# A change to a kernel

A Trainium2 kernel in raw Bass. Each change is traced through the code before it is run; then its result is given, and at the end why.

## The inputs

From the reference program:

~~~python
kernel_name = 'mk_metaformer_d4_conv_nhwc128_r4_2532b5'
~~~

The reference program's inputs, by name, type and shape:

~~~text
x: float32 [1, 128, 128, 32]
L0_conv_ln_in_w: float32 [32]
L0_conv_ln_in_b: float32 [32]
L0_conv_Wga: float32 [32, 32]
L0_conv_bga: float32 [32]
L0_conv_Wla: float32 [32, 32]
L0_conv_bla: float32 [32]
L0_conv_Wgb: float32 [32, 32]
L0_conv_bgb: float32 [32]
L0_conv_Wlb: float32 [32, 32]
L0_conv_blb: float32 [32]
L0_conv_ln_o_w: float32 [32]
L0_conv_ln_o_b: float32 [32]
L0_conv_Wgo: float32 [32, 32]
L0_conv_bgo: float32 [32]
L0_conv_Wlo: float32 [32, 32]
L0_conv_blo: float32 [32]
L0_ffn_gate_w: float32 [16, 32]
L0_ffn_gate_b: float32 [16]
L0_ffn_weight1: float32 [16, 33, 128]
L0_ffn_weight2: float32 [16, 129, 32]
L1_conv_mask: float32 [1, 128, 128]
L1_conv_w_ap: float32 [32, 32]
L1_conv_b_ap: float32 [32]
L1_conv_w_ag: float32 [32, 32]
L1_conv_b_ag: float32 [32]
L1_conv_w_bp: float32 [32, 32]
L1_conv_b_bp: float32 [32]
L1_conv_w_bg: float32 [32, 32]
L1_conv_b_bg: float32 [32]
L1_conv_w_g: float32 [32, 32]
L1_conv_b_g: float32 [32]
L1_conv_w_z: float32 [32, 32]
L1_conv_b_z: float32 [32]
L1_conv_ln_in_w: float32 [32]
L1_conv_ln_in_b: float32 [32]
L1_conv_ln_out_w: float32 [32]
L1_conv_ln_out_b: float32 [32]
L1_ffn_W: float32 [32, 32]
L1_ffn_V: float32 [32, 32]
L1_ffn_gamma: float32 [32]
L1_ffn_beta: float32 [32]
L2_conv_W: float32 [9, 32, 32]
L2_ffn_W: float32 [32, 32]
L2_ffn_V: float32 [32, 32]
L2_ffn_gamma: float32 [32]
L2_ffn_beta: float32 [32]
L3_conv_norm_g: float32 [32]
L3_conv_norm_b: float32 [32]
L3_conv_w1: float32 [32, 64]
L3_conv_b1: float32 [64]
L3_conv_w2: float32 [32, 64]
L3_conv_b2: float32 [64]
L3_conv_wg: float32 [32, 32]
L3_conv_bg: float32 [32]
L3_conv_onorm_g: float32 [32]
L3_conv_onorm_b: float32 [32]
L3_conv_wo: float32 [32, 32]
L3_conv_bo: float32 [32]
L3_ffn_router_w: float32 [32, 8]
L3_ffn_router_b: float32 [8]
L3_ffn_expert_w: float32 [8, 32, 32]
L3_ffn_expert_b: float32 [8, 32]
~~~

## The kernel

This version passes the check below. Parts that the changes do not touch are left out, as marked.

~~~python
from contextlib import ExitStack
import concourse.bass as bass
from concourse import mybir
from concourse.alu_op_type import AluOpType as ALU
F32 = mybir.dt.float32
I32 = mybir.dt.int32
BF16 = mybir.dt.bfloat16
ACT = mybir.ActivationFunctionType
AX = mybir.AxisListType
N = 128
C = 32
G, S = 4, 32
NC = N * C
GC = G * C
BANK = 512
# ... lines 16 to 18 left out
SQ = S // Q
E0, K0, H0 = 16, 8, 128
SEG = N // E0
SEGI = N // SEG
SEGT = SEGI * N
E3 = 8
SLOTS = 4
# ... lines 26 to 32 stand in the diff
NCH = NC // CHUNK
NS = NCH // STREAMS
NCH_N = N // CHUNK
NS_N = NCH_N // STREAMS
STREAM_ORDER = ((0, 1), (1, 0))
ROWCH = N // CHUNK
ROWS_S = ROWCH // STREAMS
GENERAL_ROUNDS = G * NCH - 1
GENERAL_SCANS = ROWCH - 1
# ... lines 42 to 48 stand in the diff
FAR = 1.0e30
FIXED_TOL = 2.0 ** -22
SCAN_TOL = 2.0 * FIXED_TOL
PAR = {}
_at = 0
for _name, _count in (
    [(f"{l}_w", 160) for l in ("L0", "L1", "L3")] + [(f"{l}_wo", 32) for l in ("L0", "L1", "L3")]
    + [(f"{l}_{v}", 1) for l in ("L0", "L1", "L3") for v in ("lnw", "lnb", "low", "lob")]
    + [("gate", E0), ("gate_b", 1), ("conv", TAPS * C)]
    + [(f"{l}_{v}", n) for l in ("R1", "R2") for v, n in (("W", C), ("VT", C), ("gamma", 1), ("beta", 1))]
# ... lines 59 to 72 left out
        self.name, self.s, self.at = name, {}, {}
# ... lines 74 to 80 left out
def build(nc, x_d, par_d, row_d, mask_d, w1_d, w2_d, w2l_d, out_d):
    with ExitStack() as ctx:
        def sb(name, shape, dt=F32):
            return ctx.enter_context(nc.sbuf_tensor(name, shape, dt))
# ... lines 85 to 87 left out
        XC = sb("x_cols", [N, NC])
# ... lines 89 to 91 left out
        AB = sb("ab", [N, 2 * NC])
# ... lines 93 to 95 left out
        TMP = sb("tmp", [N, 2, 2 * BANK])
        par = sb("par", [GC, NPAR])
        row = sb("row", [1, NROW])
        mask = sb("mask", [N, N])
        stats = sb("stats", [N, 4, N])
        moments = sb("moments", [N, Q, SQ * G, 3])
        ident = sb("ident", [N, N])
        d32 = sb("d32", [N, C])
        d16 = sb("d16", [N, E0])
        e16 = sb("e16", [E0, SEG, E0])
# ... lines 106 to 111 stand in the diff
        shift = sb("shift", [N, N])
        eps = sb("eps", [N, 4])
        onesf = sb("onesf", [1, N])
        warm_out = sb("warm_out", [1, 32])
        wp = {l: sb(f"wp_{l}", [GC, 2, 5 * C]) for l in TRIS}
        wo = {l: sb(f"wo_{l}", [GC, 2, GC]) for l in TRIS}
        bo = {l: sb(f"bo_{l}", [N, C]) for l in TRIS}
# ... lines 119 to 122 left out
        gate_cent = sb("gate_cent", [GC, E0])
        fold = sb("fold", [GC, GC])
        gw = sb("gw", [GC, 2, N])
        PSUM = ctx.enter_context(nc.psum_tensor("psum", [N, 8 * BANK], F32))
        def bank(b, cols=BANK, n=1):
            return PSUM[:, b * BANK:b * BANK + (n - 1) * BANK + cols]
        def blocks(t):
            return t[:, 0:NC].rearrange("p (g s c) -> p g s c", g=G, s=S)
        def pcol(name, rows=GC):
            a, n = PAR[name]
            return par[0:rows, a:a + n]
# ... lines 134 to 142 left out
        const_dve = sem("const_dve")
        const_act = sem("const_act")
        X_LOADED = [[(x_in[q * LOADS // Q], 16 * G)] for q in range(Q)]
        families = {
            "norm": "moments:8 std:8 rstd:8 centred:8 z:8",
            "scale": "moments:8 std:8 rstd:8 z:8",
            "turn": "zt_ps:8 zt:8",
            "weights": "w_half:4 w_dve:4 w_pe:1",
            "ones": "one:8",
# ... lines 152 to 158 stand in the diff
        def stage(name, kinds, own="", src=None, dst=None, scratch=None, eps=0, e2=0.0):
            L = Stage(name, src, dst, scratch, eps, e2)
            for kind in kinds.split():
                if kind not in shared:
                    shared[kind] = [0, {}]
                    for word in families[kind].split():
                        shared[kind][1][word.split(":")[0]] = sem(f"{kind}_{word.split(':')[0]}")
                before, sems = shared[kind]
                shared[kind][0] += 1
                for word in families[kind].split():
                    key, n = word.split(":")
                    L.s[key], L.at[key] = sems[key], before * int(n)
            for key in own.split():
                L.s[key], L.at[key] = sem(f"{name}_{key}"), 0
# ... lines 173 to 177 left out
        f0 = stage("F0", "scale turn", "w_gate w_dve lg_ps lg_act pad best top neg cand_ps cand fin mk_ps mk sel exp esum tot_ps tot w wt_ps"
                   " wt_act wt_dve pool_ps pl plt_ps plt h_ps h o_ps outm_ps outm y_ps done", src=XC, eps=1, e2=0.0)
        t1 = stage("L1", "norm weights ones tri", src=XC, scratch=XR, eps=0, e2=EPS)
        r1 = stage("R1", "scale turn rec", "g_ps g_y0 g_y1 g_edge_ps g_edge g_turned", src=XC, eps=1, e2=0.0)
        v1 = stage("V1", "turn_x", src=XC, dst=XR)
        sc = stage("SC", "norm turn", "pads w_dve w_pool conv row0 row1 kept size chk chk_ps flag g_conv g_row0 g_row1 g_turned"
                   " y_ps done", src=XR, eps=2, e2=0.0)
        v2 = stage("V2", "turn_x", src=XR, dst=XC)
        r2 = stage("R2", "scale turn rec", "g_ps g_y0 g_y1 g_edge_ps g_edge g_turned", src=XC, eps=1, e2=0.0)
        t3 = stage("L3", "norm weights ones tri", src=XC, scratch=XR, eps=0, e2=EPS)
        f3 = stage("F3", "norm ones turn", "w_dve w_pe rank hot rt_ps top diff sg e_ps e_mul e_half e_last e_quart e_sum done", src=XC, eps=1, e2=0.0)
# ... lines 189 to 193 left out
        t1.ready = [[(f0.s["done"], min(2 * (q % 4) + 2 + SEGI * (q // 4), SEGI // 2))] for q in range(Q)]
        r1.ready = x_chunks(t1)
        v1.ready = x_done(r1)
        sc.ready = [turned(v1)] * Q
        v2.ready = x_done(sc)
        r2.ready = [turned(v2)] * Q
        t3.ready = x_chunks(r2)
        f3.ready = x_chunks(t3)
        for L in (t0, t1, t3, f3):
            L.function = ACT.Sigmoid
        f0.function = ACT.Exp
        f0.outputs_of, r1.outputs_of = t0, t1
        t3.banks_free = x_done(r2)
# ... lines 207 to 219 left out
        def ln_dve_step(dve, L, u):
            X4 = by_block(L.src) if L is sc else blocks(L.src).rearrange("p g s c -> p s g c")
            Z4 = by_block(Z)
            STD, RSTD = ln_parts()
            q, before = u, u - 1
# ... lines 225 to 232 left out
            if 0 <= before < Q:
                r, c = slice(SQ * before, SQ * u), last_channel(L)
                dve.wait_ge(L.s["std"], L.at["std"] + before + 1)
                dve.reciprocal(RSTD[:, before], STD[:, before]).then_inc(L.s["rstd"], 1)
                if "centred" not in L.s:
                    return
                dve.wait_ge(L.s["moments"], L.at["moments"] + before + 1)
# ... lines 240 to 242 left out
        def ln_act_step(act, L, u):
            STD, _ = ln_parts()
# ... lines 245 to 260 left out
        def ln_pool_step(pool, L, u):
            q = u - 1
            if 0 <= q < Q:
# ... lines 264 to 272 left out
                _, RSTD = ln_parts()
                pool.tensor_tensor(Z4[:, r, :, 0:c], values[:, r, :, 0:c],
                                   RSTD[:, q].unsqueeze(3).to_broadcast([N, SQ, G, c]), ALU.mult).then_inc(L.s["z"], 1)
# ... lines 276 to 293 left out
        def turn_pe(pe, L, b, src, ps="zt_ps", act="zt_act", dve="zt_dve"):
# ... lines 295 to 299 left out
        def turn_copy(eng, L, b, dst, done, ps="zt_ps"):
# ... lines 301 to 339 left out
        def consts_dve(dve):
            dve.wait_ge(const_pool, POOL_CONSTS)
            i3 = ident[:, :]
            dve.tensor_reduce(d32[:, :], i3.rearrange("p (g c) -> p c g", g=G), AX.X, ALU.add).then_inc(const_dve, 1)
            dve.tensor_reduce(m4[:, :], i3.rearrange("p (g c) -> p g c", g=G), AX.X, ALU.add).then_inc(const_dve, 1)
            dve.tensor_reduce(d16[:, :], i3.rearrange("p (s e) -> p e s", e=E0), AX.X, ALU.add).then_inc(const_dve, 1)
            dve.tensor_reduce(m8[:, :], i3.rearrange("p (s e) -> p s e", e=E0), AX.X, ALU.add).then_inc(const_dve, 1)
            dve.wait_ge(const_dve, 4)
            g_c = [N, G, C]
            dve.tensor_scalar(cent[:, :].rearrange("p (g c) -> p g c", g=G), m4[:, :].unsqueeze(2).to_broadcast(g_c),
                              -1.0 / C, None, ALU.mult).then_inc(const_dve, 1)
            dve.wait_ge(const_dve, 5)
            dve.tensor_tensor(cent[:, :], cent[:, :], ident[:, :], ALU.add).then_inc(const_dve, 1)
            dve.tensor_scalar(same32[:, :, :], d32[:, :].unsqueeze(1).to_broadcast(g_c), 1.0 / G, None, ALU.mult)\
                .then_inc(const_dve, 1)
            dve.tensor_copy(same16[:, :, :], d16[:, :].unsqueeze(1).to_broadcast([N, SEG, E0])).then_inc(const_dve, 1)
            dve.tensor_copy(e16[:, :, :], d16[0:E0, :].unsqueeze(1).to_broadcast([E0, SEG, E0])).then_inc(const_dve, 1)
            dve.tensor_scalar(fold[:, :].rearrange("p (g c) -> p g c", g=G), m4[:, :].unsqueeze(2).to_broadcast(g_c),
                              d32[:, C - 1:C], -1.0, ALU.mult, ALU.mult).then_inc(const_dve, 1)
# ... lines 359 to 364 stand in the diff
                pe.matmul(out, lnb_at, w0, start=False, stop=False)
            return pe.matmul(out, last[0:1, :, :], b, start=False, stop=True)
        def by_groups(w, k):
            shape = [GC, k, G, C]
            return w.rearrange("p (k c) -> p k c", k=k).unsqueeze(2).to_broadcast(shape), \
                m4[:, :].unsqueeze(1).unsqueeze(3).to_broadcast(shape)
        TRI_W = 4
        def tri_weights1_dve(dve, L):
            l, sm = L.name, L.s["w_half"]
# ... lines 374 to 377 left out
            dve.wait_ge(sm, L.at["w_half"] + 2)
            dve.tensor_tensor(wotmp[l][:, 0:GC].rearrange("p (g c) -> p g c", g=G),
                              wotmp[l][:, GC:].unsqueeze(1).to_broadcast([GC, G, C]),
                              m4[:, :].unsqueeze(2).to_broadcast([GC, G, C]), ALU.mult).then_inc(sm, 1)
        def tri_weights2_dve(dve, L):
            l, sm = L.name, L.s["w_dve"]
            dve.wait_ge(L.s["w_pe"], L.at["w_pe"] + 1)
            dve.wait_ge(const_dve, DVE_CONSTS)
            dve.tensor_tensor(wp[l][:, :, :], bank(L.wbank)[:, 0:5 * C].unsqueeze(1).to_broadcast([GC, 2, 5 * C]),
                              m2[:, :].unsqueeze(2).to_broadcast([GC, 2, 5 * C]), ALU.mult).then_inc(sm, 1)
# ... lines 388 to 390 left out
            if L is t0:
                dve.tensor_copy(gate_cent[:, :], bank(L.wbank)[:, 320:320 + E0]).then_inc(f0.s["w_gate"], 1)
        def tri_weights_pe(pe, L):
            l = L.name
            pe.wait_ge(const_dve, DVE_CONSTS)
            pe.wait_ge(L.s["w_half"], L.at["w_half"] + TRI_W)
            pe.matmul(bank(L.wbank)[:, 160:192], pcol(f"{l}_lob", C).to_broadcast([C, N]), pcol(f"{l}_wo", C),
# ... lines 398 to 400 left out
            if L is t0:
                pe.matmul(bank(L.wbank)[:, 320:320 + E0], cent[:, :], pcol("gate"), start=True, stop=True)
            fold_biases(pe, bank(L.wbank)[:, 0:5 * C], scaled[l][:, :], prow(f"{l}_b"), lnb_at[l][:, :], pcol(f"{l}_w", C))\
                .then_inc(L.s["w_pe"], 1)
# ... lines 405 to 412 left out
        def tri_pe(pe, L):
            l = L.name
            def project(s):
# ... lines 416 to 418 left out
                for h in range(2):
                    rows = slice(h * HALF_ROWS, (h + 1) * HALF_ROWS)
# ... lines 421 to 424 left out
            for b in range(S // 4):
                turn_z_pe(pe, L, b)
                if b == ahead:
                    pe.wait_ge(L.s["w_dve"], L.at["w_dve"] + TRI_W)
# ... lines 429 to 450 left out
            def out_project(b):
# ... lines 452 to 454 left out
                for k in range(4):
                    for h in range(2):
                        rows = slice(h * HALF_ROWS, (h + 1) * HALF_ROWS)
# ... lines 458 to 482 left out
        def tri_act(act, L, after):
            for s in range(S):
                act.wait_ge(L.s["proj"], L.at["proj"] + s + 1)
                act.activation(GATE[:, s * GC:(s + 1) * GC].rearrange("p (h g c) -> p h g c", h=2, g=2),
                               slot(s)[:, :, :, 4 * C:], ACT.Sigmoid).then_inc(L.s["gate"], 1)
                if s >= SLOTS:
                    act.wait_ge(L.s["lin"], L.at["lin"] + s - SLOTS + 1)
                act.activation(SIG[:, s % SLOTS, :].rearrange("p (h g w) -> p h g w", h=2, g=2),
                               slot(s)[:, :, :, 0:2 * C], ACT.Sigmoid).then_inc(L.s["sig"], 1)
# ... lines 492 to 584 left out
        def tri_pool(pool, L, after):
            X4 = blocks(L.src)
            XB = L.scratch
            pool.wait_ge(L.s["w_dve"], L.at["w_dve"] + TRI_W)
# ... lines 589 to 592 left out
            for t in range(TRI_LN + LN_STEPS if after else S // 4 + 4):
                b = t - 3
                if 0 <= b < S // 4:
                    pool.wait_ge(L.s["o_rstd"], L.at["o_rstd"] + b + 1)
                    g = GATE[:, b * BANK:(b + 1) * BANK].rearrange("p (n c) -> p n c", c=C)
                    pool.tensor_tensor(g, g, stats[:, 3, 16 * b:16 * b + 16].unsqueeze(2).to_broadcast([N, 16, C]),
                                       ALU.mult).then_inc(L.s["o_rg"], 1)
                b = t - 4
                if 0 <= b < S // 4:
                    pool.wait_ge(L.s["o_mul"], L.at["o_mul"] + b + 1)
                    pool.tensor_tensor(X4[:, :, 4 * b:4 * b + 4, :].rearrange("p g s c -> p s g c"),
                                       XB[:, b * BANK:(b + 1) * BANK].rearrange("p (s g c) -> p s g c", s=4, g=G),
                                       TMP[:, b % 2, 0:BANK].rearrange("p (s g c) -> p s g c", s=4, g=G), ALU.add)\
# ... lines 606 to 621 left out
                src = bank(b % 4).rearrange("p (c n) -> p c n", c=4)
                if odd:
                    eng.tensor_copy(dst[:, 4 * b:4 * b + 4, :], src).then_inc(V.s["dve"], 1)
                else:
                    eng.activation(dst[:, 4 * b:4 * b + 4, :], src, ACT.Copy).then_inc(V.s["act"], 1)
        LOG = AB[:, 0:SEGT + K0]
        REPL = AB[:, SEGT + K0:2 * (SEGT + K0)]
# ... lines 629 to 635 stand in the diff
        small = sb("small", [N, 16])
        pool32 = sb("pool32", [N, C])
        pool_g = sb("pool_g", [N, G, C])
        w1 = sb("w1", [GC, E0 // G, H0])
        w1_bias = sb("w1_bias", [E0, H0])
        w2 = sb("w2", [H0, E0, C])
        w2l = sb("w2l", [C, E0])
        hid = sb("hid", [N, E0])
        pooled = sb("pooled", [GC, E0 // G, G])
        o2 = sb("o2", [C, SEG, E0])
        outm = sb("outm", [N, SEG, C])
        def f0_weights_dve(dve):
            v = gw[:, :, :].rearrange("p q (b r e) -> p q b r e", b=G, r=2)
            dve.wait_ge(f0.s["w_gate"], f0.at["w_gate"] + 1)
            for q in range(2):
                dve.tensor_tensor(v[:, q, :, q, :], gate_cent[:, :].unsqueeze(1).to_broadcast([GC, G, E0]),
                                  m4[:, :].unsqueeze(2).to_broadcast([GC, G, E0]), ALU.mult).then_inc(f0.s["w_dve"], 1)
        def f0_pe(pe):
            L = f0
            pe.wait_ge(L.s["w_dve"], L.at["w_dve"] + 2)
# ... lines 656 to 661 left out
                    pe.wait_ge(L.s["zt"], L.at["zt"] + b + 1)
                    m = pe.matmul(bank(AS_FREED[r]), gw[:, q, :], ZT[:, 4 * b:4 * b + 4, :], start=(q == 0), stop=(q == 1))
                    if q == 1:
                        m.then_inc(L.s["lg_ps"], 1)
            tri_weights_pe(pe, t1)
            pe.wait_ge(L.s["top"], L.at["top"] + 1)
            for s in range(SEG):
# ... lines 669 to 685 stand in the diff
                if b >= 2:
                    pe.wait_ge(L.s["wt_dve" if b % 2 else "wt_act"], L.at["wt_dve" if b % 2 else "wt_act"] + b // 2)
                for k in range(4):
                    i = 4 * b + k
                    m = pe.transpose(bank(2 + b % 2)[:, k * N:(k + 1) * N], WGT[:, i * N:(i + 1) * N], ident[:, :])
                m.then_inc(L.s["wt_ps"], 1)
                if b == 1:
                    pe.wait_ge(L.s["esum"], L.at["esum"] + 1)
                    pe.matmul(bank(6)[:, 256:257], same16[:, :, :], small[:, 4:5], start=True, stop=True)\
# ... lines 695 to 697 left out
            pool_rows(SEGI // 4 - 1).then_inc(L.s["pool_ps"], 1)
            pe.wait_ge(L.s["pl"], L.at["pl"] + 4)
            pe.matmul(bank(6)[:, 264:264 + E0], pool_g[:, :, :], d16[:, :], start=True, stop=True).then_inc(L.s["plt_ps"], 1)
            pe.wait_ge(par_in, PAR_LOADS)
            pe.matmul(bank(2, E0), w1_bias[:, :], ident[0:E0, 0:E0], start=True, stop=False)
            pe.wait_ge(L.s["plt"], L.at["plt"] + 1)
            for k in range(E0 // G):
                m = pe.matmul(bank(2)[:, k * G:(k + 1) * G], w1[:, k, :], pooled[:, k, :],
                              start=False, stop=(k == E0 // G - 1))
            m.then_inc(L.s["h_ps"], 1)
            pe.wait_ge(L.s["h"], L.at["h"] + 1)
            for e in range(E0):
# ... lines 710 to 714 left out
            for V, count in ((t1, TRI_W), (t3, TRI_W), (f3, 2), (r1, 1), (r2, 1)):
                pe.wait_ge(V.s["w_dve"], V.at["w_dve"] + count)
            for b in range(SEGI // 2):
                if b >= 4:
                    pe.wait_ge(L.s["done"], L.at["done"] + b - 3)
                for k in range(2):
                    i = 2 * b + k
                    m = pe.matmul(bank(2 + b % 4)[:, k * SEG * C:(k + 1) * SEG * C], WGT[:, i * N:(i + 1) * N],
                                  outm[:, :, :], start=True, stop=True)
                m.then_inc(L.s["y_ps"], 1)
        def f0_act(act):
            L = f0
            for b in range(4):
                act.wait_ge(L.s["lg_ps"], L.at["lg_ps"] + b + 1)
                act.activation(LOG[:, b * BANK:(b + 1) * BANK], bank(AS_FREED[b]), ACT.Identity, bias=pcol("gate_b"))\
                    .then_inc(L.s["lg_act"], 1)
            act.wait_ge(L.s["neg"], L.at["neg"] + 1)
            act.activation(PROB, LOG[:, 0:SEGT], ACT.Exp, bias=small[:, 0:1], accum_out=small[:, 1:2])\
                .then_inc(L.s["exp"], 1)
            act.wait_ge(L.s["mk"], L.at["mk"] + 2)
            act.activation(small[:, 3:4], small[:, 6:7], ACT.Exp, bias=top[:, 0, 0:1], scale=-1.0)\
                .then_inc(L.s["exp"], 1)
            warm_table(act, ACT.Gelu)
            for b in range(0, SEGI // 4, 2):
                act.wait_ge(L.s["wt_ps"], L.at["wt_ps"] + b + 1)
                act.activation(WT[:, 4 * b:4 * b + 4, :], bank(2 + b % 2), ACT.Copy).then_inc(L.s["wt_act"], 1)
            act.wait_ge(L.s["h_ps"], L.at["h_ps"] + 1)
            act.activation(hid[:, :], bank(2, E0), ACT.Gelu).then_inc(L.s["h"], 1)
# ... lines 743 to 745 left out
        def f0_dve(dve):
            L = f0
            for b in range(4):
                dve.wait_ge(L.s["lg_act"], L.at["lg_act"] + b + 1)
# ... lines 750 to 753 left out
            dve.tensor_scalar(small[:, 0:1], top[:, 0, 0:1], -1.0, None, ALU.mult).then_inc(L.s["neg"], 1)
            dve.wait_ge(L.s["pad"], L.at["pad"] + 1)
            dve.wait_ge(L.s["cand_ps"], L.at["cand_ps"] + 1)
            nk = SEG * K0
            dve.tensor_copy(cand[:, 0, 0:nk], bank(6)[0:E0, 0:nk]).then_inc(L.s["cand"], 1)
# ... lines 759 to 767 left out
            seg = TMP[:, 1, 0:nk].rearrange("p (s k) -> p s k", s=SEG)
            dve.tensor_tensor(seg, bank(7, nk).rearrange("p (s k) -> p s k", s=SEG),
                              m8[:, :].unsqueeze(2).to_broadcast([N, SEG, K0]), ALU.mult).then_inc(L.s["mk"], 1)
            dve.tensor_copy(small[:, 6:7], bank(7)[:, nk:nk + 1]).then_inc(L.s["mk"], 1)
            dve.wait_ge(L.s["mk"], L.at["mk"] + 1)
            dve.tensor_reduce(top[:, 1, :], seg.rearrange("p s k -> p k s"), AX.X, ALU.add).then_inc(L.s["sel"], 1)
            dve.wait_ge(L.s["sel"], L.at["sel"] + 1)
            dve.tensor_tensor(top[:, 2, :], top[:, 1, :], top[:, 0, :], ALU.mult).then_inc(L.s["sel"], 1)
            dve.tensor_scalar(top[:, 3, :], top[:, 1, :], -1.0, FAR, ALU.add, ALU.mult).then_inc(L.s["sel"], 1)
            dve.wait_ge(L.s["sel"], L.at["sel"] + 3)
            dve.tensor_tensor(top[:, 4, :], top[:, 2, :], top[:, 3, :], ALU.add).then_inc(L.s["sel"], 1)
# ... lines 779 to 783 left out
            for b in range(SEGI // 4):
                cols = slice(b * BANK, (b + 1) * BANK)
# ... lines 786 to 788 left out
            dve.tensor_tensor(small[:, 4:5], small[:, 1:2], small[:, 3:4], ALU.mult).then_inc(L.s["esum"], 1)
            for b in range(1, SEGI // 4, 2):
                dve.wait_ge(L.s["wt_ps"], L.at["wt_ps"] + b + 1)
                dve.tensor_copy(WT[:, 4 * b:4 * b + 4, :], bank(2 + b % 2)).then_inc(L.s["wt_dve"], 1)
                if b == 1:
                    dve.wait_ge(L.s["tot_ps"], L.at["tot_ps"] + 1)
                    dve.reciprocal(small[:, 2:3], bank(6)[:, 256:257]).then_inc(L.s["tot"], 1)
                    dve.wait_ge(L.s["tot"], L.at["tot"] + 1)
                    dve.tensor_tensor(small[:, 5:6], small[:, 2:3], small[:, 3:4], ALU.mult).then_inc(L.s["tot"], 1)
                    later_weights_dve(dve)
# ... lines 799 to 807 stand in the diff
            dve.tensor_reduce(small[:, 7:8], pool32[:, :], AX.X, ALU.add).then_inc(L.s["pl"], 1)
            dve.wait_ge(L.s["pl"], L.at["pl"] + 3)
            dve.tensor_scalar(pool_g[:, :, :], pool32[:, :].unsqueeze(1).to_broadcast([N, G, C]), float(C), small[:, 7:8],
                              ALU.mult, ALU.subtract).then_inc(L.s["pl"], 1)
            dve.wait_ge(L.s["plt_ps"], L.at["plt_ps"] + 1)
            dve.scalar_tensor_tensor(out=pooled[:, :, :],
                                     in0=bank(6)[:, 264:264 + E0].rearrange("p (k r) -> p k r", r=G), scalar=1.0 / C,
                                     in1=m4[:, :].unsqueeze(1).to_broadcast([GC, E0 // G, G]), op0=ALU.mult, op1=ALU.mult)\
                .then_inc(L.s["plt"], 1)
            dve.wait_ge(L.s["o_ps"], L.at["o_ps"] + 1)
            dve.tensor_tensor(o2[:, :, :], bank(6)[0:C, 320:320 + E0].unsqueeze(1).to_broadcast([C, SEG, E0]),
                              w2l[:, :].unsqueeze(1).to_broadcast([C, SEG, E0]), ALU.add).then_inc(L.s["plt"], 1)
            dve.wait_ge(L.s["outm_ps"], L.at["outm_ps"] + 1)
            dve.scalar_tensor_tensor(out=outm[:, :, :], in0=bank(6)[:, 352:352 + C].unsqueeze(1).to_broadcast([N, SEG, C]),
                                     scalar=small[:, 5:6], in1=own, op0=ALU.mult, op1=ALU.mult)\
                .then_inc(L.s["outm"], 1)
            xi = XC[:, :].rearrange("p (s i c) -> p i s c", s=SEG, i=SEGI)
            for b in range(SEGI // 2):
                dve.wait_ge(L.s["y_ps"], L.at["y_ps"] + b + 1)
                for k in range(2):
                    x = xi[:, 2 * b + k]
                    i = dve.tensor_tensor(x, x, bank(2 + b % 4)[:, k * SEG * C:(k + 1) * SEG * C]
                                          .rearrange("p (s c) -> p s c", s=SEG), ALU.add)
# ... lines 831 to 833 left out
            for u in range(SEGI // 4, LN_STEPS):
                ln_dve_step(dve, t1, u)
        Y = AB[:, 0:(N + 1) * S].rearrange("p (n s) -> p n s", s=S)
        inner = Y[:, CHUNK:N:CHUNK, :]
# ... lines 838 to 845 left out
        w_cent = sb("w_cent", [GC, C + 1])
        rec_w = {}
        for L in (r1, r2):
            rec_w[L.name] = {k: sb(f"{L.name}_{k}", [GC, GC]) for k in ("wbd", "wraw", "vt")}
            rec_w[L.name] |= {"wbn": wbn, "wbnt": wbnt}
        def rec_weights1_dve(dve, L):
            W, w = rec_w[L.name], pcol(f"{L.name}_W")
            g_c = [GC, G, C]
            groups = m4[:, :].unsqueeze(2).to_broadcast(g_c)
            dve.tensor_reduce(w_cent[:, 0:1], w, AX.X, ALU.add).then_inc(L.s["w_sum"], 1)
            dve.tensor_tensor(W["vt"][:, :].rearrange("p (g c) -> p g c", g=G),
                              pcol(f"{L.name}_VT").unsqueeze(1).to_broadcast(g_c), groups, ALU.mult).then_inc(L.s["w_half"], 1)
            dve.wait_ge(L.s["w_sum"], L.at["w_sum"] + 1)
            dve.tensor_scalar(w_cent[:, 1:], w, float(C), w_cent[:, 0:1], ALU.mult, ALU.subtract).then_inc(L.s["w_cent"], 1)
            dve.wait_ge(L.s["w_cent"], L.at["w_cent"] + 1)
            dve.scalar_tensor_tensor(out=W["wbd"][:, :].rearrange("p (g c) -> p g c", g=G),
                                     in0=w_cent[:, 1:].unsqueeze(1).to_broadcast(g_c), scalar=1.0 / C, in1=groups,
                                     op0=ALU.mult, op1=ALU.mult).then_inc(L.s["w_half"], 1)
        def rec_weights2_dve(dve, L):
            dve.wait_ge(L.s["w_pe"], L.at["w_pe"] + 1)
            dve.tensor_copy(rec_w[L.name]["wraw"][:, :], bank(L.wbank)[:, L.wcol:L.wcol + GC]).then_inc(L.s["w_dve"], 1)
        def rec_weights_pe(pe, L):
            pe.wait_ge(L.s["w_half"], L.at["w_half"] + 2)
            pe.transpose(bank(L.wbank)[:, L.wcol:L.wcol + GC], rec_w[L.name]["wbd"][:, :], ident[:, :])\
                .then_inc(L.s["w_pe"], 1)
        ZTIME = ZT[:, :, :].rearrange("p s f -> p (s f)").rearrange("p (n s) -> p n s", s=S)
        def chunks(t, off, h):
            return t[:, bass.ds(off + h * NS_N * CHUNK, NS_N, CHUNK), :]
        def rec_step(pe, L, off, k, h):
            W, o = rec_w[L.name], bank(2 * h + k, NS)
            return (pe.matmul(o, W["wbnt"][:, :], chunks(ZTIME, off, h), start=True, stop=False),
                    lambda: pe.matmul(o, W["vt"][:, :], chunks(Y, off, h), start=False, stop=True))
        def rec_pe(pe, L):
            W = rec_w[L.name]
            def turn_y(b):
                for s in range(4 * b, 4 * b + 4):
                    m = pe.transpose(bank(4 + b % 4)[:, s % 4 * N:(s % 4 + 1) * N], Y[:, 1:, s], ident[:, :])
                return m
            pe.wait_ge(L.s["w_dve"], L.at["w_dve"] + 1)
            for b in range(-1, 8):
# ... lines 886 to 891 left out
                if b >= 6:
                    pe.wait_ge(L.s["wx"], L.at["wx"] + b - 5)
                pe.matmul(bank(AS_FREED[b % 6]), W["wraw"][:, :], ZTIME[:, :, 4 * b:4 * b + 4], start=True, stop=True)\
                    .then_inc(L.s["wx_ps"], 1)
            same = same32[:, :, :]
            pe.wait_ge(L.s["bn"], L.at["bn"] + 1)
            pe.matmul(bank(6)[:, 0:1], same, mv[:, 0:1], start=True, stop=True).then_inc(L.s["bn_ps"], 1)
            pe.wait_ge(L.s["bn"], L.at["bn"] + 4)
            pe.matmul(bank(7)[:, 0:1], same, mv[:, 4:5], start=True, stop=True).then_inc(L.s["bn_ps"], 1)
            pe.wait_ge(L.s["bnw"], L.at["bnw"] + 4)
            pe.transpose(bank(6)[:, 0:GC], W["wbn"][:, :], ident[:, :]).then_inc(L.s["bn_ps"], 1)
            pe.wait_ge(L.s["bnw"], L.at["bnw"] + 5)
# ... lines 904 to 910 stand in the diff
                            pe.matmul(bank(4, 1), shift[:, :], Y[:, N, S - 1:], start=True, stop=True)\
                                .then_inc(L.s["edge_ps"], 1)
                        if r == 1 and k == 0 and h == 0:
                            pe.wait_ge(L.s["edge"], L.at["edge"] + 2)
                        pe.wait_ge(L.s[f"step_y{h}"], L.at[f"step_y{h}"] + before + k + 1)
                        recur().then_inc(L.s["step_ps"], 1)
            for h in range(STREAMS):
                pe.wait_ge(L.s[f"step_y{h}"], L.at[f"step_y{h}"] + STEPS + 1)
            pe.matmul(bank(0, 1), shift[:, :], Y[:, N, S - 1:], start=True, stop=True).then_inc(L.s["edge_ps"], 1)
# ... lines 920 to 927 left out
            with pe.If(differs != 0):
                with pe.Fori(0, GENERAL_ROUNDS) as r:
                    for h in range(STREAMS):
                        pe.wait_ge(L.s[f"g_y{h}"], r * CHUNK + (L.at[f"g_y{h}"] + 1))
                    pe.matmul(bank(4, 1), shift[:, :], Y[:, N, S - 1:], start=True, stop=True)\
                        .then_inc(L.s["g_edge_ps"], 1)
                    with pe.Fori(0, CHUNK // 2) as pair:
                        for k in range(2):
                            for h in range(STREAMS):
                                if k == h == 0:
                                    pe.wait_ge(L.s["g_edge"], r * 2 + (L.at["g_edge"] + 2))
                                _, recur = rec_step(pe, L, pair * 2 + k, k, h)
                                pe.wait_ge(L.s[f"g_y{h}"], r * CHUNK + pair * 2 + (L.at[f"g_y{h}"] + k + 1))
                                recur().then_inc(L.s["g_ps"], 1)
                for h in range(STREAMS):
                    pe.wait_ge(L.s[f"g_y{h}"], L.at[f"g_y{h}"] + GENERAL_ROUNDS * CHUNK + 1)
# ... lines 944 to 949 left out
        def rec_act(act, L):
            act.wait_ge(L.s["bnc"], L.at["bnc"] + 1)
            act.activation(mv[:, 6:7], mv[:, 5:6], ACT.Sqrt, bias=eps[:, 1:2]).then_inc(L.s["std1"], 1)
            warm_table(act, ACT.Sigmoid)
            act.wait_ge(L.s["bnw"], L.at["bnw"] + 3)
            bias = mv[:, 9:10]
            for r, (first, steps, before) in enumerate(ROUNDS):
                for k in range(steps):
                    for n, h in enumerate(STREAM_ORDER[r]):
# ... lines 959 to 965 stand in the diff
            with act.If(differs != 0):
                with act.Fori(0, GENERAL_ROUNDS) as r:
                    with act.Fori(0, CHUNK // 2) as pair:
                        for k in range(2):
                            for h in range(STREAMS):
                                act.wait_ge(L.s["g_ps"], r * (2 * CHUNK) + pair * 4 + (L.at["g_ps"] + 2 * k + h + 1))
                                act.activation(chunks(Y, pair * 2 + (k + 1), h), bank(2 * h + k, NS), ACT.Sigmoid,
                                               bias=bias).then_inc(L.s[f"g_y{h}"], 1)
# ... lines 974 to 980 stand in the diff
            dve.wait_ge(L.s["flag"], L.at["flag"] + 1)
            dve.tensor_scalar(flag_i[:, :], flag_f[:, :], bound, None, ALU.is_gt).then_inc(L.s["flag"], 1)
        def rec_dve(dve, L, after):
            W = rec_w[L.name]
            for b in range(8):
                dve.wait_ge(L.s["wx_ps"], L.at["wx_ps"] + b + 1)
                dve.bn_stats(bns[:, b, :], bank(AS_FREED[b % 6])).then_inc(L.s["wx"], 1)
            dve.wait_ge(L.s["wx"], L.at["wx"] + 8)
            dve.bn_aggr(mv[:, 0:2], bns[:, :, :].rearrange("p b k -> p (b k)")).then_inc(L.s["bn"], 1)
            dve.wait_ge(L.s["bn_ps"], L.at["bn_ps"] + 1)
            dve.wait_ge(L.s["bn"], L.at["bn"] + 1)
            dve.tensor_tensor(mv[:, 2:3], mv[:, 0:1], bank(6, 1), ALU.subtract).then_inc(L.s["bn"], 1)
            dve.wait_ge(L.s["bn"], L.at["bn"] + 2)
            dve.tensor_tensor(mv[:, 3:4], mv[:, 2:3], mv[:, 2:3], ALU.mult).then_inc(L.s["bn"], 1)
            dve.wait_ge(L.s["bn"], L.at["bn"] + 3)
            dve.tensor_tensor(mv[:, 4:5], mv[:, 3:4], mv[:, 1:2], ALU.add).then_inc(L.s["bn"], 1)
            dve.wait_ge(L.s["bn_ps"], L.at["bn_ps"] + 2)
            dve.tensor_copy(mv[:, 5:6], bank(7, 1)).then_inc(L.s["bnc"], 1)
            dve.wait_ge(L.s["std1"], L.at["std1"] + 1)
            dve.reciprocal(mv[:, 7:8], mv[:, 6:7]).then_inc(L.s["bnw"], 1)
            dve.wait_ge(L.s["bnw"], L.at["bnw"] + 1)
            dve.tensor_tensor(mv[:, 8:9], mv[:, 7:8], pcol(f"{L.name}_gamma"), ALU.mult).then_inc(L.s["bnw"], 1)
            dve.wait_ge(L.s["bnw"], L.at["bnw"] + 2)
            dve.tensor_tensor(mv[:, 11:12], bank(6, 1), mv[:, 8:9], ALU.mult).then_inc(L.s["bnc"], 1)
            dve.wait_ge(L.s["bnc"], L.at["bnc"] + 2)
            dve.tensor_tensor(mv[:, 9:10], pcol(f"{L.name}_beta"), mv[:, 11:12], ALU.subtract).then_inc(L.s["bnw"], 1)
            dve.tensor_scalar(W["wbn"][:, :], W["wbd"][:, :], mv[:, 8:9], None, ALU.mult).then_inc(L.s["bnw"], 1)
            dve.wait_ge(L.s["bn_ps"], L.at["bn_ps"] + 3)
            dve.tensor_copy(W["wbnt"][:, :], bank(6, GC)).then_inc(L.s["bnw"], 1)
            dve.wait_ge(L.s["edge_ps"], L.at["edge_ps"] + 1)
            dve.tensor_copy(Y[:, 0, 0:1], bank(4, 1)).then_inc(L.s["edge"], 1)
            dve.tensor_copy(Y[:, 0, 1:], Y[:, N, 0:S - 1]).then_inc(L.s["edge"], 1)
            dve.tensor_copy(old[:, :, :], inner).then_inc(L.s["edge"], 1)
            for h in range(STREAMS):
                dve.wait_ge(L.s[f"step_y{h}"], L.at[f"step_y{h}"] + STEPS + 1)
            dve.wait_ge(L.s["edge"], L.at["edge"] + 3)
            dve.tensor_tensor(moved[:, 1:, :], inner, old[:, :, :], ALU.subtract).then_inc(L.s["chk"], 1)
            dve.tensor_tensor(moved[:, 0, 1:], Y[:, N, 0:S - 1], Y[:, 0, 1:], ALU.subtract).then_inc(L.s["chk"], 1)
            dve.wait_ge(L.s["edge_ps"], L.at["edge_ps"] + 2)
            dve.tensor_tensor(moved[:, 0, 0:1], bank(0, 1), Y[:, 0, 0:1], ALU.subtract).then_inc(L.s["chk"], 1)
            dve.wait_ge(L.s["chk"], L.at["chk"] + 3)
            dve.tensor_reduce(mv[:, 10:11], moved[:, :, :].rearrange("p b s -> p (b s)"), AX.X, ALU.max,
# ... lines 1023 to 1028 left out
            with dve.If(differs != 0):
                with dve.Fori(0, GENERAL_ROUNDS) as r:
                    dve.wait_ge(L.s["g_edge_ps"], L.at["g_edge_ps"] + r + 1)
                    dve.tensor_copy(Y[:, 0, 0:1], bank(4, 1)).then_inc(L.s["g_edge"], 1)
                    dve.tensor_copy(Y[:, 0, 1:], Y[:, N, 0:S - 1]).then_inc(L.s["g_edge"], 1)
# ... lines 1034 to 1051 left out
        def scan_weights_pool(pool):
            pool.memset(toep[:, :, :, :], 0.0).then_inc(sc.s["w_dve"], 1)
            pool.wait_ge(sc.s["w_dve"], sc.at["w_dve"] + 1)
# ... lines 1055 to 1076 left out
        def scan_pe(pe):
# ... lines 1078 to 1090 left out
            for r, (first, steps, before) in enumerate(ROUNDS):
                if r >= 1:
                    for h in range(STREAMS):
                        pe.wait_ge(L.s[f"row{h}"], L.at[f"row{h}"] + before + 1)
                    pe.wait_ge(L.s["kept"], L.at["kept"] + 1)
                for k in range(steps):
                    for h in range(STREAMS):
                        pe.wait_ge(L.s[f"row{h}"], L.at[f"row{h}"] + before + k + 1)
                        step(first + k, h).then_inc(L.s["conv"], 1)
            for h in range(STREAMS):
                pe.wait_ge(L.s[f"row{h}"], L.at[f"row{h}"] + STEPS + 1)
# ... lines 1102 to 1111 left out
            with pe.If(differs != 0):
                with pe.Fori(0, GENERAL_SCANS) as r:
                    with pe.Fori(0, CHUNK // 2) as pair:
                        for k in range(2):
                            for h in range(STREAMS):
                                if k == h == 0:
                                    pe.wait_ge(L.s["g_row1"], r * CHUNK + (L.at["g_row1"] + 1))
                                pe.wait_ge(L.s[f"g_row{h}"], r * CHUNK + pair * 2 + (L.at[f"g_row{h}"] + k + 1))
                                step(pair * 2 + k, h).then_inc(L.s["g_conv"], 1)
                for h in range(STREAMS):
                    pe.wait_ge(L.s[f"g_row{h}"], L.at[f"g_row{h}"] + GENERAL_SCANS * CHUNK + 1)
# ... lines 1123 to 1128 left out
        def scan_dve(dve):
# ... lines 1130 to 1138 left out
            for r, (first, steps, before) in enumerate(ROUNDS):
                if r >= 1:
                    dve.wait_ge(L.s["row0"], L.at["row0"] + before + 1)
                    dve.wait_ge(L.s["row1"], L.at["row1"] + before + 1)
                    dve.tensor_copy(kept, ends).then_inc(L.s["kept"], 1)
                    dve.wait_ge(L.s["kept"], L.at["kept"] + 1)
                for k in range(steps):
                    for h in range(STREAMS):
                        dve.wait_ge(L.s["conv"], L.at["conv"] + 2 * (before + k) + h + 1)
                        row_step(first + k, h).then_inc(L.s[f"row{h}"], 1)
# ... lines 1149 to 1154 left out
            dve.wait_ge(L.s["row0"], L.at["row0"] + STEPS + 1)
            dve.wait_ge(L.s["row1"], L.at["row1"] + STEPS + 1)
# ... lines 1157 to 1159 left out
            dve.tensor_reduce(mv[:, 10:11], differ, AX.X, ALU.max, apply_absolute_value=True).then_inc(L.s["chk"], 1)
# ... lines 1161 to 1165 left out
            with dve.If(differs != 0):
                with dve.Fori(0, GENERAL_SCANS) as r:
                    with dve.Fori(0, CHUNK // 2) as pair:
                        for k in range(2):
                            for h in range(STREAMS):
                                dve.wait_ge(L.s["g_conv"], r * (2 * CHUNK) + pair * 4 + (L.at["g_conv"] + 2 * k + h + 1))
                                row_step(pair * 2 + k, h).then_inc(L.s[f"g_row{h}"], 1)
                dve.wait_ge(L.s["g_turned"], L.at["g_turned"] + 1)
            for b in range(NB // 4):
                dve.wait_ge(L.s["y_ps"], L.at["y_ps"] + b + 1)
                x = XR[:, b * BANK:(b + 1) * BANK]
                dve.tensor_tensor(x, x, bank(4 + b % 4), ALU.add).then_inc(L.s["done"], 1)
# ... lines 1178 to 1201 left out
        def f3_weights_dve(dve):
            L = f3
            dve.wait_ge(L.s["w_pe"], L.at["w_pe"] + 1)
            src = bank(L.wbank)
            dve.tensor_tensor(wr[:, :, :], src[:, 0:E3].unsqueeze(1).to_broadcast([GC, G, E3]),
                              m4[:, :].unsqueeze(2).to_broadcast([GC, G, E3]), ALU.mult).then_inc(L.s["w_dve"], 1)
            dve.tensor_tensor(we[:, :, :], src[:, E3:F3_COLS].unsqueeze(1).to_broadcast([GC, 2, E3 * C]),
                              m2[:, :].unsqueeze(2).to_broadcast([GC, 2, E3 * C]), ALU.mult).then_inc(L.s["w_dve"], 1)
        def f3_weights_pe(pe):
            a, b = PAR["router"][0], ROW["router_b"][0]
            fold_biases(pe, bank(f3.wbank)[:, 0:F3_COLS], par[:, a:a + F3_COLS], row[0:1, b:b + F3_COLS])\
                .then_inc(f3.s["w_pe"], 1)
        def f3_pe(pe):
            L = f3
            pe.wait_ge(L.s["w_dve"], L.at["w_dve"] + 2)
# ... lines 1217 to 1232 left out
            def expert(s):
                if s >= 2:
                    pe.wait_ge(L.s["e_mul"], L.at["e_mul"] + s - 1)
                if s % 2:
                    for q in range(2):
                        for h in range(2):
                            rows = slice(h * HALF_ROWS, (h + 1) * HALF_ROWS)
                            m = pe.matmul(bank(4 + h)[:, q * E3 * C:(q + 1) * E3 * C], ZT[rows, s, :], we[rows, q, :],
                                          start=True, stop=True)
                else:
                    for g in range(G):
                        rows = slice(g * C, (g + 1) * C)
# ... lines 1245 to 1268 left out
        def f3_act(act):
            L = f3
            act.wait_ge(L.s["diff"], L.at["diff"] + 1)
            act.activation(W1S, DIF, ACT.Sigmoid).then_inc(L.s["sg"], 1)
            act.activation(W2S, DIF, ACT.Sigmoid, scale=-1.0).then_inc(L.s["sg"], 1)
        def f3_dve(dve):
# ... lines 1275 to 1295 left out
            then(dve.scalar_tensor_tensor(out=RT[2], in0=RT[1], scalar=-FAR, in1=LOGITS, op0=ALU.mult, op1=ALU.add))
# ... lines 1297 to 1300 left out
            then(dve.tensor_tensor(RT[4], RT[5], RT[3], ALU.add))
            wts = RT[4].rearrange("p (s g) e -> p s e g", g=G)
            def weigh(s):
# ... lines 1304 to 1306 left out
                dve.tensor_tensor(WEIGHED[:, s % 4, :].rearrange("p (e g c) -> p e g c", e=E3, g=G), f3_out(s),
                                  wts[:, s].unsqueeze(3).to_broadcast([N, E3, G, C]), ALU.mult).then_inc(L.s["e_mul"], 1)
            def add_pair(j):
                dve.wait_ge(L.s["e_sum"], L.at["e_sum"] + j + 1)
                dve.tensor_tensor(pair_x(j), pair_x(j), bank(6 + j % 2, 2 * GC).rearrange("p (s g c) -> p s g c", s=2, g=G),
                                  ALU.add).then_inc(L.s["done"], 1)
# ... lines 1313 to 1325 left out
        def half_sum(eng, s, done="e_half"):
            halves = WEIGHED[:, s % 4, :].rearrange("p (a e f) -> p a e f", a=2, f=GC)
            eng.tensor_tensor(HALVES[:, s // 2 % 4, :, s % 2, :], halves[:, 0], halves[:, 1], ALU.add)\
                .then_inc(f3.s[done], 1)
        def quarter_sum(eng, j, done="e_quart"):
            halves = HALVES[:, j % 4, :, 1, :]
            eng.tensor_tensor(halves[:, 0:2], halves[:, 0:2], halves[:, 2:4], ALU.add).then_inc(f3.s[done], 1)
        def f3_pool(pool):
            L = f3
            pool.wait_ge(L.s["sg"], L.at["sg"] + 1)
            pool.tensor_tensor(RT[5], RT[1], W1S.unsqueeze(2).to_broadcast([N, N, E3]), ALU.mult).then_inc(L.s["hot"], 1)
# ... lines 1337 to 1339 left out
                    pool.wait_ge(L.s["e_sum"], L.at["e_sum"] + s // 2 - 3)
                half_sum(pool, s)
                if s % 2:
                    pool.wait_ge(L.s["e_half"], L.at["e_half"] + s + 1)
                    quarter_sum(pool, s // 2)
        for L, b, col in ((t0, 2, 0), (t1, 0, 0), (t3, 1, 0), (f3, 4, 0), (r1, 5, 0), (r2, 5, GC)):
            L.wbank, L.wcol = b, col
# ... lines 1347 to 1354 stand in the diff
            f3_weights_dve(dve)
            rec_weights2_dve(dve, r1)
            rec_weights2_dve(dve, r2)
        block = ctx.enter_context(nc.Block())
        @block.sync
        def _(sp):
            XC4, D4 = blocks(XC), x_d.rearrange("(g s) j c -> j g s c", g=G)
            for q in range(LOADS):
# ... lines 1363 to 1365 left out
                r = slice(q * S // LOADS, (q + 1) * S // LOADS)
# ... lines 1367 to 1369 left out
            for r in range(G):
                sp.dma_start(w1[r * C:(r + 1) * C, :, :], w1_d[0:C, r:E0:G, :]).then_inc(par_in, 16)
# ... lines 1372 to 1381 left out
        def _(pool):
# ... lines 1383 to 1389 left out
            tri_pool(pool, t1, r1)
            rec_pool(pool, r1)
            ln_pool(pool, sc)
            scan_pool(pool)
            ln_pool(pool, r2)
            rec_pool(pool, r2)
# ... lines 1396 to 1399 left out
        def _(act):
# ... lines 1401 to 1415 left out
        def _(dve):
# ... lines 1417 to 1437 left out
        def _(pe):
# ... lines 1439 to 1450 left out
def packed(inputs, np):
    def col(a, rows=N):
# ... lines 1453 to 1471 left out
    rows = [i[L0 + n] for n in ("bga", "bgb", "bla", "blb", "bgo")]
# ... lines 1473 to 1499 left out
~~~

## The check

Each version is built for the chip and then run in the instruction-level simulator with its race detector on. The run must end, and the outputs must be finite and agree with the reference within bounds. A version can fail by a data race, a semaphore race, a deadlock, NaN or inf, wrong values, a read of memory that it has not written, or a refusal by the build. The simulator fills memory that was never written with NaN and refuses most reads of bytes that still belong to an earlier tile.

## Change 1, to the kernel above

~~~diff
--- before.py
+++ after.py
@@ -26,7 +26,7 @@
 HALF_ROWS = G * C // 2
 TAPS = 9
 CHUNK = 16
-WARM = 12
+WARM = 11
 ROUNDS = ((CHUNK - WARM, WARM, 0), (0, CHUNK, WARM))
 STEPS = WARM + CHUNK
 STREAMS = 2
@@ -42,7 +42,7 @@
 EPS, EPS_C = 1e-5, 1e-6
 TRIS = ("L0", "L1", "L3")
 POOL_CONSTS = 11
-DVE_CONSTS = 12
+DVE_CONSTS = 13
 PAR_FIRST = 16 * 2
 PAR_LOADS = 16 * (3 + G + 1)
 SCAN_COPIES = 36
@@ -106,6 +106,7 @@
         m4 = sb("m4", [N, G])
         m2 = sb("m2", [N, 2])
         m8 = sb("m8", [N, SEG])
+        odd_even = sb("odd_even", [N, 2])
         cent = sb("cent", [GC, GC])
         same32 = sb("same32", [N, G, C])
         same16 = sb("same16", [N, SEG, E0])
@@ -152,7 +153,8 @@
             "tri": "zt_ps:8 zt:8 proj:32 sig:32 gate:32 lin:32 k_ps:8 k_act:4 k_dve:4 kt_ps:8 kt:8"
                    " o_ps:8 o_sq:8 o_sum:8 o_std:8 o_rstd:8 o_rg:8 o_mul:8 xg:8 xb:8 done:8",
             "turn_x": "ps:8 act:4 dve:4",
-            "rec": "w_sum:1 w_cent:1 w_half:2 w_dve:1 w_pe:1 wx_ps:8 wx:8 bn:4 bnc:2 bn_ps:3 std1:1 bnw:5 step_ps:56 step_y0:29 step_y1:29 edge_ps:2"
+            "rec": "w_sum:1 w_cent:1 w_half:2 w_dve:1 w_pe:1 wx_ps:8 wx:8 bn:4 bnc:2 bn_ps:3 std1:1 bnw:5 edge_ps:2"
+                   f" step_ps:{2 * STEPS} step_y0:{STEPS + 1} step_y1:{STEPS + 1}"
                    " edge:3 chk:4 chk_ps:1 flag:2 y_ps:8 done:8",
         }
         shared = {}
@@ -359,6 +361,8 @@
             dve.wait_ge(const_dve, 10)
             dve.tensor_tensor(fold[:, :], fold[:, :], ident[:, :], ALU.add).then_inc(const_dve, 1)
             dve.tensor_tensor(m2[:, :], m4[:, 0:2], m4[:, 2:4], ALU.add).then_inc(const_dve, 1)
+            dve.tensor_reduce(odd_even[:, :], m8[:, :].rearrange("p (q r) -> p r q", r=2), AX.X, ALU.add)\
+                .then_inc(const_dve, 1)
         def fold_biases(pe, out, w, b, lnb_at=None, w0=None):
             pe.matmul(out, fold[:, :], w, start=True, stop=False)
             if lnb_at is not None:
@@ -629,7 +633,7 @@
         PROB = SQR[:, 0:SEGT]
         WGT = SQR[:, SEGT:2 * SEGT]
         WT = GATE[:, 0:SEGI * N].rearrange("p (i f) -> p i f", i=SEGI)
-        PM = TMP[:, 0, 0:SEG * C].rearrange("p (s c) -> p s c", s=SEG)
+        PM = TMP[:, 0, 0:2 * C].rearrange("p (r c) -> p r c", r=2)
         best = sb("best", [N, 4 * K0])
         top = sb("top", [N, 6, K0])
         cand = sb("cand", [E0, 4, SEG * K0 + 1])
@@ -669,17 +673,22 @@
                 m = pe.matmul(bank(6)[0:E0, s * K0:(s + 1) * K0], ident[:, s * E0:(s + 1) * E0], top[:, 0, :],
                               start=True, stop=True)
             m.then_inc(L.s["cand_ps"], 1)
+            pe.wait_ge(L.s["lg_act"], L.at["lg_act"] + 4)
+            rec_weights_pe(pe, r1)
+            rec_weights_pe(pe, r2)
             pe.wait_ge(L.s["fin"], L.at["fin"] + 4)
             pe.matmul(bank(7)[:, 0:SEG * K0 + 1], e16[:, :, :], cand[:, 3, :], start=True, stop=True)\
                 .then_inc(L.s["mk_ps"], 1)
-            pe.wait_ge(L.s["lg_act"], L.at["lg_act"] + 4)
             later_weights_pe(pe)
             zi = Z[:, :].rearrange("p (r i g c) -> p i g r c", r=2, i=SEGI, g=G)
             def pool_rows(b):
                 name = "wt_dve" if b % 2 else "wt_act"
                 pe.wait_ge(L.s[name], L.at[name] + b // 2 + 1)
                 for i in range(4 * b, 4 * b + 4):
-                    m = pe.matmul(bank(7)[:, 128:128 + SEG * C], WT[:, i, :], zi[:, i], start=(i == 0), stop=(i == SEGI - 1))
+                    for q in range(SEG // 2):
+                        rows = slice(q * 2 * E0, (q + 1) * 2 * E0)
+                        m = pe.matmul(bank(7)[rows, 128:128 + 2 * C], WT[:, i, rows], zi[:, i, q],
+                                      start=(i == 0), stop=(i == SEGI - 1))
                 return m
             for b in range(SEGI // 4):
                 pe.wait_ge(L.s["w"], L.at["w"] + b + 1)
@@ -799,9 +808,9 @@
             dve.wait_ge(L.s["pool_ps"], L.at["pool_ps"] + 1)
             own = m8[:, :].unsqueeze(2).to_broadcast([N, SEG, C])
             dve.wait_ge(L.s["tot"], L.at["tot"] + 2)
-            dve.scalar_tensor_tensor(out=PM, in0=bank(7)[:, 128:128 + SEG * C].rearrange("p (s c) -> p s c", s=SEG),
-                                     scalar=small[:, 5:6], in1=own, op0=ALU.mult, op1=ALU.mult)\
-                .then_inc(L.s["pl"], 1)
+            dve.scalar_tensor_tensor(out=PM, in0=bank(7)[:, 128:128 + 2 * C].rearrange("p (r c) -> p r c", r=2),
+                                     scalar=small[:, 5:6], in1=odd_even[:, :].unsqueeze(2).to_broadcast([N, 2, C]),
+                                     op0=ALU.mult, op1=ALU.mult).then_inc(L.s["pl"], 1)
             dve.wait_ge(L.s["pl"], L.at["pl"] + 1)
             dve.tensor_reduce(pool32[:, :], PM.rearrange("p s c -> p c s"), AX.X, ALU.add).then_inc(L.s["pl"], 1)
             dve.wait_ge(L.s["pl"], L.at["pl"] + 2)
@@ -904,7 +913,7 @@
             for r, (first, steps, before) in enumerate(ROUNDS):
                 for k in range(steps):
                     for n, h in enumerate(STREAM_ORDER[r]):
-                        _, recur = rec_step(pe, L, first + k, k % 2, h)
+                        _, recur = rec_step(pe, L, first + k, (before + k) % 2, h)
                         if r == 1 and k == n == 0:
                             for each in range(STREAMS):
                                 pe.wait_ge(L.s[f"step_y{each}"], L.at[f"step_y{each}"] + before + 1)
@@ -959,7 +968,7 @@
                         act.wait_ge(L.s["step_ps"], L.at["step_ps"] + 2 * (before + k) + n + 1)
                         if r == 1 and k == steps - 1 and n == 0:
                             act.wait_ge(L.s["edge"], L.at["edge"] + 3)
-                        act.activation(chunks(Y, first + k + 1, h), bank(2 * h + k % 2, NS), ACT.Sigmoid,
+                        act.activation(chunks(Y, first + k + 1, h), bank(2 * h + (before + k) % 2, NS), ACT.Sigmoid,
                                        bias=bias).then_inc(L.s[f"step_y{h}"], 1)
             act.wait_ge(L.s["flag"], L.at["flag"] + 2)
             differs = act.value_load(flag_i[0:1, 0:1], min_val=0, max_val=1)
@@ -974,7 +983,7 @@
         def rec_pool(pool, L):
             pool.wait_ge(L.s["z"], L.at["z"] + Q)
             for h in range(STREAMS):
-                pool.memset(chunks(Y, CHUNK - WARM, h), 0.0).then_inc(L.s[f"step_y{h}"], 1)
+                pool.memset(chunks(Y, CHUNK - WARM, h), 0.5).then_inc(L.s[f"step_y{h}"], 1)
         def set_flag(dve, L, differences, bound):
             dve.wait_ge(L.s["chk_ps"], L.at["chk_ps"] + 1)
             dve.tensor_reduce(flag_f[:, :], differences, AX.X, ALU.max).then_inc(L.s["flag"], 1)
@@ -1347,8 +1356,6 @@
         def later_weights_pe(pe):
             tri_weights_pe(pe, t3)
             f3_weights_pe(pe)
-            rec_weights_pe(pe, r1)
-            rec_weights_pe(pe, r2)
         def later_weights_dve(dve):
             tri_weights2_dve(dve, t1)
             tri_weights2_dve(dve, t3)
~~~

### Trace

1. The hunks, in order.
- WARM goes 12 to 11, so ROUNDS = ((5, 11, 0), (0, 16, 11)) and STEPS = 27.
- DVE_CONSTS goes 12 to 13.
- `odd_even` [N, 2] F32 is new, 8 bytes per partition.
- The "rec" family takes its step counts from STEPS.
- One more `tensor_reduce` in `consts_dve` writes `odd_even`.
- PM shrinks to TMP[:, 0, 0:64], as (r c).
- In `f0_pe`, the `lg_act` wait and both `rec_weights_pe` calls move ahead of the `fin` wait; they write bank 5, columns 0:256.
- `pool_rows` makes four 32-row matmuls per i into bank 7, columns 128:192.
- The PM product uses `odd_even`.
- `rec_pe` and `rec_act` pick their bank by (before + k) % 2.
- The Y seed is 0.5.
- `later_weights_pe` loses the two rec calls.

2. Constants. The increments of `const_dve` are 4 reduces, cent (5), cent add (6), same32 (7), same16 (8), e16 (9), fold (10), fold add (11), m2 (12), odd_even (13), which equals DVE_CONSTS. The new reduce reads m8, written by one of the first four, and `dve.wait_ge(const_dve, 4)` stands before it. m8 is [N, 8]; "p (q r) -> p r q" with r=2 gives [N, 2, 4], reduced over X to [N, 2]. The result is 1 where (p // 16) % 2 == r.

3. Is `odd_even` complete before the PM product on the same queue? A VectorE read after write on the same engine needs a wait or an explicit drain; the Trainium skill's VectorE page says that the automatic DRAIN after each op does not make it safe. `tri_weights2_dve` waits `const_dve >= DVE_CONSTS`, now 13, and `later_weights_dve` calls it for t1 and t3 inside `f0_dve` at b == 1, before the `pool_ps` wait. That covers it.

4. Family counts. The string gives step_ps:54, step_y0:28, step_y1:28, with a leading space before "step_ps", so `split()` separates it from "edge_ps:2". Increments per stage: PE 2 × 27 = 54; each step_y has 1 memset plus 27 activations = 28. For r2 the bases are 54 and 28, exactly what r1 leaves. The final wait `STEPS + 1` = 28 matches.

5. Recurrence banks. Let j = before + k.
- Round 0: j = 0..10, chunk offsets 5..15, bank 2h + j % 2, ending at j = 10 on bank 2h.
- Round 1: j = 11 on bank 2h+1, up to j = 26 on bank 2h.
- ACT uses the same expression, so both sides agree.

Can the early `wbnt` matmul, issued inside `rec_step` before its own wait, overwrite a bank ACT still reads? At j = 11, h = 1 it writes bank 3, last read by ACT at j = 9. PE had already waited `step_y1 >= 11` at j = 10, meaning the memset and activations 0..9. With the old k % 2, j = 10 and j = 11 would both have been bank 2h; the new expression removes that collision. Middle trip j = 18: bank 2h, read at j = 16, covered by the wait at j = 17.

6. After the last step, j = 26 sits on banks 0 and 2, and the closing shift matmul writes bank 0. PE first waits both step_y at 28, so ACT has read it. In the general rounds the first matmul also goes to bank 0, after DVE's read for `moved`: that read counts into chk 3, which precedes the reduce behind the flag. Hidden lines 920 to 927 contain the PE's flag read.

7. Y contents. The memset fills chunks(Y, 5, h), and the first step reads chunks(Y, 5). Round 0 writes offsets 6..16; round 1 reads offset 0 and writes 1..16, so the 0.5 seed is overwritten. Offset 16 of chunk c is offset 0 of chunk c+1, produced by round 0. `old` is copied before the last step through `edge >= 3`. If 11 warm steps do not converge, the flag starts the general rounds, so the seed and the shorter warm-up affect whether that path runs.

8. The scan also uses ROUNDS. Its waits use before = 11 and STEPS = 27 symbolically: conv 2(before + k) + h + 1, row before + k + 1. `step` and `row_step` take the offset first + k: 5..15, then 0..15. Parity runs 1,0,...,1 then 0, so a bank chosen by offset parity would still alternate. Their bodies and the scan's seed are left out.

9. Moved rec transposes. They write bank 5. Who last used bank 5? It was t0's output projection, whose last reads PE has waited for through `o_mul` at 8; the logits use `AS_FREED[0]` to `AS_FREED[3]`, banks 6, 7, 2 and 3, not bank 5. The ZT copies precede the logits matmuls, through the `zt` waits. Earlier t0 work precedes F0's Z. DVE is meanwhile on bank 6 for `cand`. No printed access to bank 5 competes.
DVE reads bank 5 in `rec_weights2_dve(r1)` after waiting f3's `w_pe`; f3's matmuls now follow both transposes, and PE matmuls complete in program order, so r2's transpose is finished too. The y matmuls reach bank 5 at b = 3 after waits on the r1 and r2 `w_dve`.

10. Could the move deadlock? PE now needs the rec `w_half` at 2 and 4 before issuing `mk_ps`, on which DVE's selection depends. Those increments come from `rec_weights1_dve`, whose inputs are par and m4 only. Its call site is in left-out lines. A call after the `mk_ps` wait would be a cycle; nothing printed puts it there, and the printed part of `f0_dve` shows only the second halves.

11. `pool_rows`. WT[:, i, rows] is [128, 32]; zi[:, i, q] is [128, 2, 32], 64 columns; output bank 7 [32q:32q+32, 128:192]. Partitions 32q..32q+31 hold segments 2q and 2q+1. Z column s = 16r + i with group g is position 32g + 16r + i, segment 2g + r. So g = q and r = (p // 16) % 2: the only two blocks m8 previously kept, now chosen by `odd_even`. The sum over r gives the same pool32.

12. Accumulation. Four groups are open in bank 7 at once. The Trainium skill's PSUM page states that a first matmul clears bits only in the bank and the quadrants it writes, and that groups in different quadrants are independent. Each q is one whole quadrant, with start at i = 0 and stop at i = 15. The groups share one full-height row tile and differ in column tile, which may share a bank. The `mk` data in columns 0:65 was read before `w`, on which WT depends.

13. Are output starts 0/32/64/96 legal? The skill's TensorE page gives exactly those column-tile positions, set by the output's start partition. `pool_ps` is incremented by the last matmul, q = 3 of i = 15; PE matmuls complete in order, so the other quadrants are finished. `own` stays defined for `outm`. In the PM product, the shapes [N, 2, C] agree on all operands and `small[:, 5:6]` is waited through tot 2.

14. Weighing. Every changed count balances, the parity edit matches WARM = 11, and the quadrant pooling selects the same blocks. The riskiest new access is the early write of bank 5. The residual doubts are the unseen call site of `rec_weights1_dve` and the unseen scan step. A pass is the forecast.

Verdict before the run: it passes the check (chance of passing: 83 in 100).

### Result

The version passed the check. It also gave the right result on a Trainium2 chip.

## Why change 1 passed

A near version failed with a data race:

~~~text
PsumBankConflict: PSUM bank conflict (core 0): Activation READ(psum) and the earlier PE WRITE(psum) both use PSUM bank 2, partitions 0-31, and nothing orders them: the earlier instruction is PE instruction #760 and engine Activation is only synchronized with PE instructions through #759.
Prior Instruction I-5171 :  PE Matmult out=[dt.float32@psum_set+1024:[[4096, 128], [1, 128]]] in=[dt.float32@z_t_set+2048:[[4096, 128], [512, 4], [1, 32]], dt.float32@wbnt_set:[[128, 128], [1, 128]]] start_tensor_calc=True stop_tensor_calc=False tile_size=(128, 128) tile_position=(0, 0) 
[cut]
~~~

From that version to this one:

~~~diff
--- before.py
+++ after.py
@@ -154,5 +154,6 @@
                    " o_ps:8 o_sq:8 o_sum:8 o_std:8 o_rstd:8 o_rg:8 o_mul:8 xg:8 xb:8 done:8",
             "turn_x": "ps:8 act:4 dve:4",
-            "rec": "w_sum:1 w_cent:1 w_half:2 w_dve:1 w_pe:1 wx_ps:8 wx:8 bn:4 bnc:2 bn_ps:3 std1:1 bnw:5 step_ps:56 step_y0:29 step_y1:29 edge_ps:2"
+            "rec": "w_sum:1 w_cent:1 w_half:2 w_dve:1 w_pe:1 wx_ps:8 wx:8 bn:4 bnc:2 bn_ps:3 std1:1 bnw:5 edge_ps:2"
+                   f" step_ps:{2 * STEPS} step_y0:{STEPS + 1} step_y1:{STEPS + 1}"
                    " edge:3 chk:4 chk_ps:1 flag:2 y_ps:8 done:8",
         }
@@ -913,5 +914,5 @@
                 for k in range(steps):
                     for n, h in enumerate(STREAM_ORDER[r]):
-                        _, recur = rec_step(pe, L, first + k, k % 2, h)
+                        _, recur = rec_step(pe, L, first + k, (before + k) % 2, h)
                         if r == 1 and k == n == 0:
                             for each in range(STREAMS):
@@ -968,5 +969,5 @@
                         if r == 1 and k == steps - 1 and n == 0:
                             act.wait_ge(L.s["edge"], L.at["edge"] + 3)
-                        act.activation(chunks(Y, first + k + 1, h), bank(2 * h + k % 2, NS), ACT.Sigmoid,
+                        act.activation(chunks(Y, first + k + 1, h), bank(2 * h + (before + k) % 2, NS), ACT.Sigmoid,
                                        bias=bias).then_inc(L.s[f"step_y{h}"], 1)
             act.wait_ge(L.s["flag"], L.at["flag"] + 2)
~~~

The weakest place is the seam between the two recurrence rounds. `rec_step` issues its `wbnt` matmul at once, before the `step_y` wait that guards only `recur()`. So each step must write a different bank from the step ACT may still be reading.

With WARM = 11, round 0 ends at k = 10 on bank 2h. Under `k % 2`, round 1 would also begin on bank 2h. The expression `(before + k) % 2` puts j = 11 on bank 2h+1, last read at j = 9. PE's wait at j = 10 (`step_y` at 11: the memset plus activations 0 to 9) covers that read. `rec_act` uses the same expression.

The near version kept `k % 2` on both engines. It also kept the old counts 56 and 29; these set only r2's bases, so they leave the seam in r1 as it is, but r2's first `step_y` wait would ask for 30 where only 29 arrive. The new counts remove that separate fault, which the message does not report. Its message names a PE write at psum+1024, which is bank 2, so h = 1. The input z_t+2048 is offset 0 of stream 1, and the weights are `wbnt`: the first matmul of round 1. ACT is synchronised only through #759, and the conflicting write is #760. `STREAM_ORDER` puts h = 1 last in round 0 and first in round 1, so the ACT read is likely the j = 10 activation on stream 1.

The deciding rule, two engines on one bank and quadrant with no order, comes from the message; the skill's PSUM page agrees.

The trace in hindsight. The forecast was right. Step 5 decided it: it saw that under the old expression j = 10 and j = 11 "would both have been bank 2h", which is the near version's race, and it closed the new order with the right wait of 11. Recounted, one slip: step 6 says that in the general rounds "the first matmul also goes to bank 0", but the first printed there is the shift matmul into `bank(4, 1)`; bank 0 takes the first `rec_step` matmul after it. The order that step 6 argues for bank 0 is not affected.

Step 14 ranked the bank 5 write as riskiest; the near run shows the round seam was the place that broke.

Steps 8 and 10 rested on left-out lines (the scan step and the call site of `rec_weights1_dve`), as did the tail of step 12, that the `mk` data is read before `w`. For this program the pass settles the step 10 deadlock doubt and the scan's behaviour in the run; the separate chip result was right too.

To carry over. When a loop length that sets double-buffer parity changes from even to odd, check the bank across the seam between rounds, above all where a matmul is issued ahead of the wait that guards its partner.
